# Self-attention: how the negated row peaks are formed, split into high and low parts, and handed to the tensor engine, with part of the work moved from the vector engine to the Pool engine

A Trainium2 kernel in raw Bass, reviewed for correctness before it was run.

## The reference

~~~python
import numpy as np
import jax
import jax.numpy as jnp
def _softmax(x, axis=-1):
    return jax.nn.softmax(x, axis=axis)
def _gelu(x):
    return jax.nn.gelu(x, approximate=True)
def _silu(x):
    return jax.nn.silu(x)
def _sigmoid(x):
    return jax.nn.sigmoid(x)
def _layernorm(x, axis=-1, eps=1e-05):
    m = jnp.mean(x, axis=axis, keepdims=True)
    v = jnp.var(x, axis=axis, keepdims=True)
    return (x - m) / jnp.sqrt(v + eps)
def _scatter_add(tgt, idx, src, axis=0):
    return tgt.at[idx].add(src)
def _segment_sum(src, seg, n):
    return jax.ops.segment_sum(src, seg, n)
kernel_name = 'mk_pixart_seq_d2_seqx_r2_ecfdef'
def setup_inputs(seed: int=0):
    np.random.seed(seed)
    _w = jnp.asarray
    def _rec_inputs():
        import jax
        import jax.numpy as jnp
        _rk = jax.random.key(seed)
        x = -0.0003929 + 0.9999 * jax.random.normal(jax.random.fold_in(_rk, 1), (2, 2048, 512), jnp.float32)
        _lenS = 2048 - jax.random.randint(jax.random.fold_in(_rk, 7), (2,), 0, max(1, 2048 // 4) + 1, jnp.int32)
        _lenS2 = 77 - jax.random.randint(jax.random.fold_in(_rk, 8), (2,), 0, max(1, 77 // 4) + 1, jnp.int32)
        _ctx_1024P = jax.random.normal(jax.random.fold_in(_rk, 11), (2, 16, 512), jnp.float32)
        _ctx_1024c = jax.random.dirichlet(jax.random.fold_in(_rk, 511), 0.3 * jnp.ones((16,), jnp.float32), (2, 77))
        _ctx_1024t = jnp.einsum('bsk,bkd->bsd', _ctx_1024c, _ctx_1024P)
        _ctx_1024t = _ctx_1024t * jax.lax.rsqrt(jnp.mean(jnp.square(_ctx_1024t)) + 1e-12) * 0.953939
        ctx_1024 = -1.39393e-06 + 0.999914 * (_ctx_1024t + 0.3 * jax.random.normal(jax.random.fold_in(_rk, 611), (2, 77, 512), jnp.float32))
        cond_1024 = -0.00920427 + 1.00102 * jax.random.normal(jax.random.fold_in(_rk, 12), (2, 512), jnp.float32)
        return (x, ctx_1024, cond_1024)
    x, ctx_1024, cond_1024 = _rec_inputs()
    def _L0_xcond_setup():
        import jax, jax.numpy as jnp
        import numpy as np
        EPS = 1e-05
        def _ada_ln(x, c, W_ss, b_ss):
            mu = jnp.mean(x, axis=-1, keepdims=True)
            var = jnp.mean((x - mu) ** 2, axis=-1, keepdims=True)
            h = (x - mu) / jnp.sqrt(var + EPS)
            ss = jax.nn.silu(c) @ W_ss + b_ss
            scale, bias = jnp.split(ss, 2, axis=-1)
            return (1.0 + scale)[:, None, :] * h + bias[:, None, :]
        key = jax.random.key(seed)
        ks = jax.random.split(key, 12)
        B, Lq, Lkv, H = (8, 1024, 256, 512)
        s = 0.02
        return {'x_q': jax.random.normal(ks[0], (B, Lq, H), jnp.float32), 'x_kv': jax.random.normal(ks[1], (B, Lkv, H), jnp.float32), 't_vec': jax.random.normal(ks[2], (B, H), jnp.float32), 'Wq': jax.random.normal(ks[3], (H, H), jnp.float32) * s, 'bq': jnp.zeros((H,), jnp.float32), 'Wkv': jax.random.normal(ks[4], (H, 2 * H), jnp.float32) * s, 'bkv': jnp.zeros((2 * H,), jnp.float32), 'Wp': jax.random.normal(ks[5], (H, H), jnp.float32) * s, 'bp': jnp.zeros((H,), jnp.float32), 'Wss_q': jax.random.normal(ks[6], (H, 2 * H), jnp.float32) * s, 'bss_q': jnp.zeros((2 * H,), jnp.float32), 'Wss_kv': jax.random.normal(ks[7], (H, 2 * H), jnp.float32) * s, 'bss_kv': jnp.zeros((2 * H,), jnp.float32)}
    _L0_xcond_all = _L0_xcond_setup()
    _L0_xcond_in = {k: v for k, v in _L0_xcond_all.items() if k in ('Wq', 'bq', 'Wkv', 'bkv', 'Wp', 'bp', 'Wss_q', 'bss_q', 'Wss_kv', 'bss_kv')}
    del _L0_xcond_all
    def _L1_xcond_setup():
        import jax, jax.numpy as jnp
        import numpy as np
        EPS = 1e-06
        H = 16
        def layer_norm(x, gamma=None, beta=None):
            x32 = x.astype(jnp.float32)
            mu = jnp.mean(x32, axis=-1, keepdims=True)
            var = jnp.var(x32, axis=-1, keepdims=True)
            y = (x32 - mu) * jax.lax.rsqrt(var + EPS)
            if gamma is not None:
                y = y * gamma + beta
            return y.astype(x.dtype)
        def mha(q, k, v):
            B, Nq, C = q.shape
            d = C // H
            qh = q.reshape(B, Nq, H, d)
            kh = k.reshape(B, k.shape[1], H, d)
            vh = v.reshape(B, v.shape[1], H, d)
            scores = jnp.einsum('bqhd,bkhd->bhqk', qh, kh) / jnp.sqrt(jnp.asarray(d, q.dtype))
            attn = jax.nn.softmax(scores, axis=-1)
            out = jnp.einsum('bhqk,bkhd->bqhd', attn, vh)
            return out.reshape(B, Nq, C)
        key = jax.random.key(seed)
        ks = jax.random.split(key, 24)
        B, N, C, M, Cc = (4, 1024, 512, 512, 512)
        hid = 4 * C
        s = 0.02
        return {'x': jax.random.normal(ks[0], (B, N, C), jnp.float32), 'mod': jax.random.normal(ks[1], (B, C), jnp.float32), 'context': jax.random.normal(ks[2], (B, M, Cc), jnp.float32), 'ada_w': jax.random.normal(ks[3], (C, 6 * C), jnp.float32) * s, 'ada_b': jnp.zeros((6 * C,), jnp.float32), 'qkv_w': jax.random.normal(ks[4], (C, 3 * C), jnp.float32) * s, 'qkv_b': jnp.zeros((3 * C,), jnp.float32), 'self_o_w': jax.random.normal(ks[5], (C, C), jnp.float32) * s, 'self_o_b': jnp.zeros((C,), jnp.float32), 'norm2_g': jnp.ones((C,), jnp.float32), 'norm2_b': jnp.zeros((C,), jnp.float32), 'q_w': jax.random.normal(ks[6], (C, C), jnp.float32) * s, 'q_b': jnp.zeros((C,), jnp.float32), 'kv_w': jax.random.normal(ks[7], (Cc, 2 * C), jnp.float32) * s, 'kv_b': jnp.zeros((2 * C,), jnp.float32), 'cross_o_w': jax.random.normal(ks[8], (C, C), jnp.float32) * s, 'cross_o_b': jnp.zeros((C,), jnp.float32), 'mlp_w1': jax.random.normal(ks[9], (C, hid), jnp.float32) * s, 'mlp_b1': jnp.zeros((hid,), jnp.float32), 'mlp_w2': jax.random.normal(ks[10], (hid, C), jnp.float32) * s, 'mlp_b2': jnp.zeros((C,), jnp.float32)}
    _L1_xcond_all = _L1_xcond_setup()
    _L1_xcond_in = {k: v for k, v in _L1_xcond_all.items() if k in ('ada_w', 'ada_b', 'qkv_w', 'qkv_b', 'self_o_w', 'self_o_b', 'norm2_g', 'norm2_b', 'q_w', 'q_b', 'kv_w', 'kv_b', 'cross_o_w', 'cross_o_b', 'mlp_w1', 'mlp_b1', 'mlp_w2', 'mlp_b2')}
    del _L1_xcond_all
    return {'x': x, 'ctx_1024': ctx_1024, 'cond_1024': cond_1024, 'L0_xcond_Wq': _L0_xcond_in['Wq'], 'L0_xcond_bq': _L0_xcond_in['bq'], 'L0_xcond_Wkv': _L0_xcond_in['Wkv'], 'L0_xcond_bkv': _L0_xcond_in['bkv'], 'L0_xcond_Wp': _L0_xcond_in['Wp'], 'L0_xcond_bp': _L0_xcond_in['bp'], 'L0_xcond_Wss_q': _L0_xcond_in['Wss_q'], 'L0_xcond_bss_q': _L0_xcond_in['bss_q'], 'L0_xcond_Wss_kv': _L0_xcond_in['Wss_kv'], 'L0_xcond_bss_kv': _L0_xcond_in['bss_kv'], 'L1_xcond_ada_w': _L1_xcond_in['ada_w'], 'L1_xcond_ada_b': _L1_xcond_in['ada_b'], 'L1_xcond_qkv_w': _L1_xcond_in['qkv_w'], 'L1_xcond_qkv_b': _L1_xcond_in['qkv_b'], 'L1_xcond_self_o_w': _L1_xcond_in['self_o_w'], 'L1_xcond_self_o_b': _L1_xcond_in['self_o_b'], 'L1_xcond_norm2_g': _L1_xcond_in['norm2_g'], 'L1_xcond_norm2_b': _L1_xcond_in['norm2_b'], 'L1_xcond_q_w': _L1_xcond_in['q_w'], 'L1_xcond_q_b': _L1_xcond_in['q_b'], 'L1_xcond_kv_w': _L1_xcond_in['kv_w'], 'L1_xcond_kv_b': _L1_xcond_in['kv_b'], 'L1_xcond_cross_o_w': _L1_xcond_in['cross_o_w'], 'L1_xcond_cross_o_b': _L1_xcond_in['cross_o_b'], 'L1_xcond_mlp_w1': _L1_xcond_in['mlp_w1'], 'L1_xcond_mlp_b1': _L1_xcond_in['mlp_b1'], 'L1_xcond_mlp_w2': _L1_xcond_in['mlp_w2'], 'L1_xcond_mlp_b2': _L1_xcond_in['mlp_b2']}
def reference(x, ctx_1024, cond_1024, L0_xcond_Wq, L0_xcond_bq, L0_xcond_Wkv, L0_xcond_bkv, L0_xcond_Wp, L0_xcond_bp, L0_xcond_Wss_q, L0_xcond_bss_q, L0_xcond_Wss_kv, L0_xcond_bss_kv, L1_xcond_ada_w, L1_xcond_ada_b, L1_xcond_qkv_w, L1_xcond_qkv_b, L1_xcond_self_o_w, L1_xcond_self_o_b, L1_xcond_norm2_g, L1_xcond_norm2_b, L1_xcond_q_w, L1_xcond_q_b, L1_xcond_kv_w, L1_xcond_kv_b, L1_xcond_cross_o_w, L1_xcond_cross_o_b, L1_xcond_mlp_w1, L1_xcond_mlp_b1, L1_xcond_mlp_w2, L1_xcond_mlp_b2):
    import jax
    import jax.numpy as jnp
    def _L0_xcond_ref(x_q, x_kv, t_vec, Wq, bq, Wkv, bkv, Wp, bp, Wss_q, bss_q, Wss_kv, bss_kv):
        import jax, jax.numpy as jnp
        import numpy as np
        EPS = 1e-05
        def _ada_ln(x, c, W_ss, b_ss):
            mu = jnp.mean(x, axis=-1, keepdims=True)
            var = jnp.mean((x - mu) ** 2, axis=-1, keepdims=True)
            h = (x - mu) / jnp.sqrt(var + EPS)
            ss = jax.nn.silu(c) @ W_ss + b_ss
            scale, bias = jnp.split(ss, 2, axis=-1)
            return (1.0 + scale)[:, None, :] * h + bias[:, None, :]
        B, Lq, H = x_q.shape
        Lkv = x_kv.shape[1]
        nh = 16
        dh = H // nh
        xq = _ada_ln(x_q, t_vec, Wss_q, bss_q)
        xkv = _ada_ln(x_kv, t_vec, Wss_kv, bss_kv)
        q = (xq @ Wq + bq).reshape(B, Lq, nh, dh)
        kv = (xkv @ Wkv + bkv).reshape(B, Lkv, 2, nh, dh)
        k = kv[:, :, 0]
        v = kv[:, :, 1]
        scores = jnp.einsum('bqhd,bkhd->bhqk', q, k) / jnp.sqrt(jnp.float32(dh))
        attn = jax.nn.softmax(scores, axis=-1)
        out = jnp.einsum('bhqk,bkhd->bqhd', attn, v).reshape(B, Lq, H)
        return x_q + (out @ Wp + bp)
    def _L1_xcond_ref(x, mod, context, ada_w, ada_b, qkv_w, qkv_b, self_o_w, self_o_b, norm2_g, norm2_b, q_w, q_b, kv_w, kv_b, cross_o_w, cross_o_b, mlp_w1, mlp_b1, mlp_w2, mlp_b2):
        import jax, jax.numpy as jnp
        import numpy as np
        EPS = 1e-06
        H = 16
        def layer_norm(x, gamma=None, beta=None):
            x32 = x.astype(jnp.float32)
            mu = jnp.mean(x32, axis=-1, keepdims=True)
            var = jnp.var(x32, axis=-1, keepdims=True)
            y = (x32 - mu) * jax.lax.rsqrt(var + EPS)
            if gamma is not None:
                y = y * gamma + beta
            return y.astype(x.dtype)
        def mha(q, k, v):
            B, Nq, C = q.shape
            d = C // H
            qh = q.reshape(B, Nq, H, d)
            kh = k.reshape(B, k.shape[1], H, d)
            vh = v.reshape(B, v.shape[1], H, d)
            scores = jnp.einsum('bqhd,bkhd->bhqk', qh, kh) / jnp.sqrt(jnp.asarray(d, q.dtype))
            attn = jax.nn.softmax(scores, axis=-1)
            out = jnp.einsum('bhqk,bkhd->bqhd', attn, vh)
            return out.reshape(B, Nq, C)
        C = x.shape[-1]
        m = jax.nn.silu(mod) @ ada_w + ada_b
        shift_msa, scale_msa, gate_msa, shift_mlp, scale_mlp, gate_mlp = [c[:, None, :] for c in jnp.split(m, 6, axis=-1)]
        h = layer_norm(x)
        h = h * (1.0 + scale_msa) + shift_msa
        qkv = h @ qkv_w + qkv_b
        q, k, v = jnp.split(qkv, 3, axis=-1)
        h = mha(q, k, v) @ self_o_w + self_o_b
        x = x + h * gate_msa
        h = layer_norm(x, norm2_g, norm2_b)
        q = h @ q_w + q_b
        kv = context @ kv_w + kv_b
        k, v = jnp.split(kv, 2, axis=-1)
        h = mha(q, k, v) @ cross_o_w + cross_o_b
        x = x + h
        h = layer_norm(x)
        h = h * (1.0 + scale_mlp) + shift_mlp
        h = jax.nn.gelu(h @ mlp_w1 + mlp_b1) @ mlp_w2 + mlp_b2
        x = x + h * gate_mlp
        return x
    x = _L0_xcond_ref(x, ctx_1024, cond_1024, L0_xcond_Wq, L0_xcond_bq, L0_xcond_Wkv, L0_xcond_bkv, L0_xcond_Wp, L0_xcond_bp, L0_xcond_Wss_q, L0_xcond_bss_q, L0_xcond_Wss_kv, L0_xcond_bss_kv)
    x = _L1_xcond_ref(x, cond_1024, ctx_1024, L1_xcond_ada_w, L1_xcond_ada_b, L1_xcond_qkv_w, L1_xcond_qkv_b, L1_xcond_self_o_w, L1_xcond_self_o_b, L1_xcond_norm2_g, L1_xcond_norm2_b, L1_xcond_q_w, L1_xcond_q_b, L1_xcond_kv_w, L1_xcond_kv_b, L1_xcond_cross_o_w, L1_xcond_cross_o_b, L1_xcond_mlp_w1, L1_xcond_mlp_b1, L1_xcond_mlp_w2, L1_xcond_mlp_b2)
    return x
_drawn_inputs = setup_inputs
def setup_inputs(seed=0):
    import zlib
    import numpy as np
    out = dict(_drawn_inputs(seed))
    spreads = {'L0_xcond_bq': (0.0, 2.0),
     'L0_xcond_bkv': (0.0, 0.1),
     'L0_xcond_bp': (0.0, 0.1),
     'L0_xcond_bss_q': (0.0, 0.8),
     'L0_xcond_bss_kv': (0.0, 0.343),
     'L1_xcond_ada_b': (0.0, 0.1),
     'L1_xcond_qkv_b': (0.0, 0.606),
     'L1_xcond_self_o_b': (0.0, 0.28),
     'L1_xcond_norm2_g': (1.0, 0.6),
     'L1_xcond_norm2_b': (0.0, 0.8),
     'L1_xcond_q_b': (0.0, 2.0),
     'L1_xcond_kv_b': (0.0, 0.1),
     'L1_xcond_cross_o_b': (0.0, 0.1),
     'L1_xcond_mlp_b1': (0.0, 0.545),
     'L1_xcond_mlp_b2': (0.0, 0.276)}
    factors = {'L0_xcond_Wq': 6.137, 'L0_xcond_Wss_q': 8.0, 'L1_xcond_qkv_w': 2.687, 'L1_xcond_q_w': 6.68}
    for name, (base, spread) in spreads.items():
        noise = np.random.default_rng([zlib.crc32(name.encode()), seed]).standard_normal(out[name].shape)
        drawn = base * np.exp(spread * noise) if base else spread * noise
        out[name] = jnp.asarray(drawn.astype(out[name].dtype))
    for name, factor in factors.items():
        out[name] = (out[name] * factor).astype(out[name].dtype)
    return out
~~~

## The kernel before

This version passed the check below.

Parts that the change does not touch are left out, as marked.

~~~python
from contextlib import ExitStack
import numpy as np
import concourse.bass as bass
from concourse import mybir
F32 = mybir.dt.float32
F32R = mybir.dt.float32r
ALU = mybir.AluOpType
ACT = mybir.ActivationFunctionType
AX = mybir.AxisListType
P = 128
B, T, C = 2, 2048, 512
S = 77
HEADS, DH = 16, 32
HID = 4 * C
KT = C // P
HT = HID // P
W = 512
CHUNKS = T // W
TT = W // P
GH = P // DH
GROUPS = HEADS // GH
SCALE = DH ** -0.5
PARTS = [(0, 0), (0, 1), (1, 0)]
DMA = 16
MODS = (2 + 2 + 6 + 1) * KT
# ... lines 26 to 29 left out
class Weights:
    def __init__(self, nc, ctx, name, shape):
        self.raw = ctx.enter_context(nc.sbuf_tensor(name, [P] + shape, F32))
# ... lines 33 to 36 left out
def conditioning(nc, d, mod, gates, kv, preload):
    NS, NA = 2 * C // P, 6 * C // P
    with nc.cleanup_on_exit(), ExitStack() as ctx:
        sb = lambda n, s, t=F32: ctx.enter_context(nc.sbuf_tensor("cn_" + n, s, t))
        sem = lambda n: nc.alloc_semaphore("cn_" + n)
        ps = ctx.enter_context(nc.psum_tensor("cn_ps", [P, 8, W], F32))
# ... lines 43 to 75 left out
        SMALL = 15
        GROUPS_OF_MODS = [(0, [0, 1, 2, 3]), (4, [0, 1, 2, 3]), (8, [0, 1])]
# ... lines 78 to 250 left out
class Split:
    def __init__(self, nc, ctx, name, shape):
        self.hi = ctx.enter_context(nc.sbuf_tensor(name + "_hi", [P] + shape, F32R))
        self.raw = ctx.enter_context(nc.sbuf_tensor(name, [P] + shape, F32))
        self.lo = nc.alloc_sbuf_tensor_at(name + "_lo", [P] + shape, F32R, offset=nc.sbuf_base - 4 * int(np.prod(shape)))
def cross_pass(nc, d, name, x_in, x_out, own, k_in, v_in, q_mid, norm_q, norm_u, q_bias, b_out, u_out, raw, preload):
    N = B * CHUNKS
    G = GROUPS
    UNITS = GROUPS * TT
    KE = S + 1
    NW = raw.raw.shape[1]
    W_Q, W_O = NW - 2, NW - 1
    XR = 3
    HR = GH
    UR = 4 if own is None else 3
    place = lambda n: (n // CHUNKS, n % CHUNKS)
    has = lambda n: 0 <= n < N
    SLOTS = range(-2, N + 3)
    if own is None:
        PROJECTIONS = (("out", -1, 0), ("out", -1, 1), ("out", -1, 2), ("out", -1, 3), ("query", 1, 0), ("query", 1, 1), ("query", 1, 2), ("query", 1, 3))
        TURNS = ((2, -2, 2), (2, -2, 3), (1, 1, 0), (1, 1, 1), (1, 1, 2), (1, 1, 3), (2, -1, 0), (2, -1, 1))
    else:
        PROJECTIONS = (("own", 1, 1), ("own", 1, 2), ("own", 1, 3), ("out", -1, 0), ("out", -1, 1), ("out", -1, 2), ("out", -1, 3), ("query", 1, 0), ("query", 1, 1), ("query", 1, 2), ("query", 1, 3), ("own", 2, 0))
        TURNS = ((2, -2, 2), (2, -2, 3), (1, 1, 0), (1, 1, 1), (1, 1, 2), (1, 1, 3), (2, -1, 0), (2, -1, 1))
# ... lines 275 to 278 left out
    with nc.cleanup_on_exit(), ExitStack() as ctx:
        sb = lambda n, s, t=F32: ctx.enter_context(nc.sbuf_tensor(f"{name}_{n}", s, t))
        sem = lambda n: nc.alloc_semaphore(f"{name}_{n}")
        sm = ctx.enter_context(nc.psum_tensor(name + "_sm", [P, 2, W], F32))
        tr = ctx.enter_context(nc.psum_tensor(name + "_tr", [P, 2, W], F32))
        acc = ctx.enter_context(nc.psum_tensor(name + "_acc", [P, W], F32))
        pp = ctx.enter_context(nc.psum_tensor(name + "_pp", [P, 2, W], F32))
        pt = ctx.enter_context(nc.psum_tensor(name + "_pt", [P, W], F32))
# ... lines 287 to 339 left out
        def _(sp):
# ... lines 341 to 448 left out
            for r in range(XR):
                sp.wait_ge(x_stored[r], DMA * len(range(r, N, XR)))
            for r in range(UR):
                sp.wait_ge(u_stored[r], 2 * DMA * len(range(r, N * KT, UR)))
            sp.wait_ge(preloaded, DMA * len(preload))
        @block.tensor
        def _(pe):
# ... lines 456 to 512 left out
            def turn_weights(n, head):
# ... lines 514 to 516 left out
                for qt in range(TT):
                    if h == 0:
                        pe.wait_ge(norm_done, n * UNITS + g * TT + qt + 1)
                    mm = pe.transpose(tr[0:S, number % 2, qt * P:(qt + 1) * P], e[:, (n * G + g) % 2, qt, h, 0:S], ident[:])
                mm.then_inc(tr_done, 1)
# ... lines 522 to 530 left out
            def slot(m):
# ... lines 532 to 615 left out
                else:
# ... lines 617 to 708 left out
                    if has(m - 1):
                        turn(2, m - 1, 1)
            pe.wait_ge(small_in, DMA * len(small))
            for m in SLOTS:
                slot(m)
# ... lines 714 to 977 left out
        def _(dve):
            def unit_max(n, u):
                unit = n * UNITS + u
                dve.wait_ge(sm_done, unit + 1)
                src = sm[:, unit % 2, 0:GH * KE].rearrange("p (h k) -> p h k", k=KE)[:, :, 0:S]
                dve.tensor_reduce(top[:, unit % 4], src, AX.X, ALU.max).then_inc(top_done, 1)
            def unit_sub(n, u):
                unit = n * UNITS + u
                dve.wait_ge(top_done, unit + 1)
                src = sm[:, unit % 2, 0:GH * KE].rearrange("p (h k) -> p h k", k=KE)[:, :, 0:S]
                dve.tensor_tensor(src, src, top[:, unit % 4].unsqueeze(2).to_broadcast([P, GH, S]), ALU.subtract).then_inc(sub_done, 1)
            def inverse_sums(n, g):
                number = n * G + g
                dve.wait_ge(exp_done, (number + 1) * TT)
                if number >= 2:
                    dve.wait_ge(norm_done, (number - 1) * TT)
                dve.tensor_reduce(esum[:, number % 2], e[:, number % 2, :, :, 0:S], AX.X, ALU.add).then_inc(sum_done, 1)
                dve.wait_ge(sum_done, number + 1)
                dve.reciprocal(inv[:, number % 2], esum[:, number % 2]).then_inc(inv_done, 1)
            def out_rest(n, g):
                dve.wait_ge(os_hi, n * G + g + 1)
                dve.tensor_tensor(os_[:, 1, g], acc[:], os_[:, 0, g].bitcast(F32), ALU.subtract).then_inc(os_lo, 1)
            def query_rest(n, t):
                dve.wait_ge(q_hi, n * KT + t + 1)
                dve.scalar_tensor_tensor(out=qo[:, t % 2, 1], in0=bank("query", n, t), scalar=qb[:, t:t + 1],
                                         in1=qo[:, t % 2, 0].bitcast(F32), op0=ALU.add, op1=ALU.subtract).then_inc(taken["query"], 1)
            def add_out(n, tt):
                dve.wait_ge(biased, n + 1)
                dve.wait_ge(projected["out"], n * TT + tt + 1)
                dve.tensor_tensor(x[:, n % XR, tt], bank("out", n, tt), x[:, n % XR, tt], ALU.add).then_inc(taken["out"], 1)
            def add_own(n, tt):
                dve.wait_ge(own_biased, n + 1)
                dve.wait_ge(projected["own"], n * TT + tt + 1)
                dve.tensor_tensor(x[:, n % XR, tt], bank("own", n, tt), x[:, n % XR, tt], ALU.add).then_inc(taken["own"], 1)
            def statistics(which, n, tt):
                if which == 2:
# ... lines 1014 to 1027 left out
            def refine(which, n):
# ... lines 1029 to 1032 left out
                dve.wait_ge(root_done[k], n + 1)
                dve.tensor_tensor(rs[:, k], rt[:, k], rt[:, k], ALU.mult).then_inc(rs_step[k], 1)
                dve.wait_ge(rs_step[k], step + 1)
                dve.scalar_tensor_tensor(out=rs[:, k], in0=mv[:, k, :, 1], scalar=eps, in1=rs[:, k], op0=ALU.add, op1=ALU.mult).then_inc(rs_step[k], 1)
                dve.wait_ge(rs_step[k], step + 2)
                dve.tensor_scalar(rs[:, k], rs[:, k], -0.5, 1.5, ALU.mult, ALU.add).then_inc(rs_step[k], 1)
                dve.wait_ge(rs_step[k], step + 3)
                last = dve.tensor_tensor(rs[:, k], rs[:, k], rt[:, k], ALU.mult)
# ... lines 1041 to 1045 left out
            def gate_weights(b):
                if b:
                    dve.wait_ge(w_again, DMA)
                dve.tensor_tensor(raw.raw[:, 0], raw.raw[:, 0], grow[:, b].unsqueeze(1).to_broadcast([P, KT, C]), ALU.mult).then_inc(gated, 1)
            def weights_rest(k, count):
                dve.wait_ge(w_hi, count)
                dve.scalar_tensor_tensor(out=raw.lo[:, k], in0=raw.raw[:, k], scalar=SCALE if k == W_Q else 1.0, in1=w_part_hi[:, k].bitcast(F32),
                                         op0=ALU.mult, op1=ALU.subtract).then_inc(w_lo, 1)
            def slot(m):
                if own is None:
# ... lines 1056 to 1245 left out
            dve.memset(eps_col[:, 1:2], norm_u[0]).then_inc(eps_set, 1)
            dve.wait_ge(small_in, DMA * len(small))
            dve.tensor_scalar(qb[:], qb[:], SCALE, None, ALU.mult).then_inc(qb_scaled, 1)
            dve.wait_ge(qb_scaled, 1)
            if own is not None:
# ... lines 1251 to 1259 left out
        def _(pool):
            def normalise(n, tt):
# ... lines 1262 to 1267 left out
                pool.tensor_scalar(xn[:, tt], x[:, n % XR, tt], mv[:, 1, tt, 0:1], rs[:, 1, tt:tt + 1],
                                   ALU.subtract, ALU.mult).then_inc(xn_done[1], 1)
            def add_row(n):
                pool.wait_ge(xn_done[0], (n + 1) * TT)
# ... lines 1272 to 1279 left out
            def own_rest(n, t):
                pool.wait_ge(own_hi, n * KT + t + 1)
                pool.tensor_tensor(oi.lo[:, t], oi.raw[:, t], oi.hi[:, t].bitcast(F32), ALU.subtract).then_inc(own_lo, 1)
            def rest(which, n, t):
                pool.wait_ge(turn_read[which], n * KT + t + 1)
                part, r = (us, t) if which == 1 else (ut, (n * KT + t) % UR)
                pool.tensor_tensor(part.lo[:, r], part.raw[:, r], part.hi[:, r].bitcast(F32), ALU.subtract).then_inc(u_lo[which - 1], 1)
            def shares(n, g):
                number = n * G + g
                pool.wait_ge(inv_done, number + 1)
                for qt in range(TT):
                    pool.tensor_tensor(e[:, number % 2, qt, :, 0:S], e[:, number % 2, qt, :, 0:S],
                                       inv[:, number % 2, qt].unsqueeze(2).to_broadcast([P, GH, S]), ALU.mult).then_inc(norm_done, 1)
            def slot(m):
                if own is None:
# ... lines 1295 to 1318 left out
                else:
# ... lines 1320 to 1351 left out
                    if has(m + 1):
                        add_row(m + 1)
            pool.wait_ge(small_in, DMA * len(small))
            if own is not None:
                pool.tensor_tensor(brow[:], brow[:], grow[:], ALU.mult).then_inc(rows_done, 1)
                pool.wait_ge(rows_done, 1)
            for m in SLOTS:
                slot(m)
def dense_pass(nc, d, name, u_in, heads, values, raw):
    N = B * CHUNKS
    NM = KT * len(heads)
    TILES = NM + TT
    RING = 4
    place = lambda n: (n // CHUNKS, n % CHUNKS)
    with nc.cleanup_on_exit(), ExitStack() as ctx:
        sb = lambda n, s, t=F32: ctx.enter_context(nc.sbuf_tensor(f"{name}_{n}", s, t))
        sem = lambda n: nc.alloc_semaphore(f"{name}_{n}")
        pp = ctx.enter_context(nc.psum_tensor(name + "_pp", [P, RING, W], F32))
# ... lines 1370 to 1382 left out
        def _(sp):
# ... lines 1384 to 1396 left out
            for n in range(N):
                b, i = place(n)
                for t in range(TILES):
                    sp.wait_ge(freed, n * TILES + t + 1)
                    if t < NM:
                        sp.dma_start(heads[t // KT][1][:, b, t % KT * P:(t % KT + 1) * P, i * W:(i + 1) * W].rearrange("s p w -> p s w"),
                                     out[:, t % RING].bitcast(F32)).then_inc(out_stored[t % RING], DMA)
                    else:
                        sp.dma_start(values[1][b, i * W + (t - NM) * P:i * W + (t - NM + 1) * P], vout[:, t % 2]).then_inc(v_stored[t % 2], DMA)
                if n + 2 < N:
                    load_u(n + 2)
            for r in range(RING):
                sp.wait_ge(out_stored[r], DMA * (N * NM // RING))
            for r in range(2):
                sp.wait_ge(v_stored[r], DMA * (N * TT // 2))
        @block.tensor
        def _(pe):
            w = lambda k, part: raw.lo[:, k] if part else w_part_hi[:, k]
            for n in range(N):
                pe.wait_ge(u_loaded[n % 2], 2 * DMA * (n // 2 + 1))
                for t in range(TILES):
# ... lines 1418 to 1420 left out
                    if number >= RING:
                        pe.wait_ge(freed, number - RING + 1)
                    for k in range(KT):
                        for s, (pm, pw) in enumerate(PARTS):
# ... lines 1425 to 1432 left out
        def _(act):
            for k in range(len(heads) + 1):
                act.activation(w_part_hi[:, k], raw.raw[:, k], ACT.Copy).then_inc(w_hi, 1)
            act.wait_ge(small_in, DMA * (len(heads) + 1))
            for n in range(N):
                for t in range(NM):
                    act.wait_ge(done, n * TILES + t + 1)
                    if n * NM + t >= RING:
                        act.wait_ge(out_stored[t % RING], DMA * ((n * NM + t) // RING))
                    act.activation(out[:, t % RING, 0], pp[:, (n * TILES + t) % RING], ACT.Identity, bias=pbias[:, t:t + 1]).then_inc(hi_done, 1)
        @block.vector
        def _(dve):
            for k in range(len(heads) + 1):
                dve.wait_ge(w_hi, k + 1)
                dve.tensor_tensor(raw.lo[:, k], raw.raw[:, k], w_part_hi[:, k].bitcast(F32), ALU.subtract).then_inc(w_lo, 1)
            dve.wait_ge(small_in, DMA * (len(heads) + 1))
            for n in range(N):
                for t in range(TILES):
                    bank = pp[:, (n * TILES + t) % RING]
                    if t < NM:
                        dve.wait_ge(hi_done, n * NM + t + 1)
                        dve.scalar_tensor_tensor(out=out[:, t % RING, 1], in0=bank, scalar=pbias[:, t:t + 1],
                                                 in1=out[:, t % RING, 0].bitcast(F32), op0=ALU.add, op1=ALU.subtract).then_inc(freed, 1)
                    else:
                        dve.wait_ge(done, n * TILES + t + 1)
                        if n * TT + t - NM >= 2:
                            dve.wait_ge(v_stored[t % 2], DMA * ((n * TT + t - NM) // 2))
                        dve.tensor_tensor(vout[:, t % 2], bank, vrow[:], ALU.add).then_inc(freed, 1)
def attention(nc, d, name, q_in, k_in, v_in, o_out, keys, preload):
    NKT = -(-keys // P)
    KR = keys // NKT
    KC = -(-keys // W)
    KW = keys // KC
    KE = KW + KW % 2
    if KC > 1:
        UNITS = [(h, [qt], kc) for h in range(GH) for qt in range(TT) for kc in range(KC)]
    else:
        UNITS = [(h, list(range(TT)), 0) for h in range(GH)]
    U = len(UNITS)
    QR = 4
    ER = 4
    POOLED = [t for t in range(NKT - 2) if t % 3 != 2] if NKT > 2 else []
    ADDS = max(len(POOLED) - 1, 0)
    STEPS = B * GROUPS * CHUNKS
    BODY = STEPS
    TURN_KT = max(NKT - 3, 0)
    TURN = GH * (TURN_KT + 1)
    HEAD = 14 if NKT > 1 else U
    TILES = GH * NKT + 1
    RING = 3
    LATE = 1 if NKT > 1 else 2
    DIVIDE_AT = (6, 8, 32) if NKT > 1 else range(4)
    SETUP = 2 + KW % 2
    with nc.cleanup_on_exit(), ExitStack() as ctx:
        sb = lambda n, s, t=F32: ctx.enter_context(nc.sbuf_tensor(f"{name}_{n}", s, t))
        sem = lambda n: nc.alloc_semaphore(f"{name}_{n}")
        sm = ctx.enter_context(nc.psum_tensor(name + "_sm", [P, RING, W], F32))
        st = ctx.enter_context(nc.psum_tensor(name + "_st", [P, RING, W], F32))
        acc = ctx.enter_context(nc.psum_tensor(name + "_acc", [P, 2, W], F32))
        ident = sb("ident", [P, P])
        mask = sb("mask", [P, GH])
        ones = sb("ones", [P, DH])
        q = sb("q", [P, QR, GH, W], F32R)
        k = sb("k", [P, 2, GH, KC * KE], F32R)
        v = sb("v", [P, 2, NKT, P])
        e = sb("e", [P, ER, GH, W])
        if POOLED:
            esum = sb("esum", [P, GH, W])
        peak = sb("peak", [P, U])
        top = sb("top", [P, GH * TT])
        neg_hi = sb("neg_hi", [P, GH * TT], F32R)
        neg = sb("neg", [P, TT, P])
        rows = sb("rows", [P, 2, W])
        sums = sb("sums", [P, 2, 2, W])
        den_t = sb("den_t", [P, W])
        inv = sb("inv", [P, W // DH])
        inv_b = sb("inv_b", [P, W])
        inv_t = sb("inv_t", [P, 2, W])
        o = sb("o", [P, 2, W])
        small_in, set_up, act_set_up, pool_set_up = sem("small_in"), sem("set_up"), sem("act_set_up"), sem("pool_set_up")
        q_loaded = [sem(f"q_loaded{r}") for r in range(QR)]
        rows_ready = [sem(f"rows_ready{r}") for r in range(QR)]
        k_loaded, v_loaded = [sem("k_loaded0"), sem("k_loaded1")], [sem("v_loaded0"), sem("v_loaded1")]
        unit_done, unit_read = sem("unit_done"), sem("unit_read")
        top_done, neg_done, neg_ready = sem("top_done"), sem("neg_done"), sem("neg_ready")
        score_done, score_read, tile_used, e_added = sem("score_done"), sem("score_read"), sem("tile_used"), sem("e_added")
        divided, acc_read, scaled, spread = sem("divided"), sem("acc_read"), sem("scaled"), sem("spread")
        DIVIDES = 3 if NKT > 1 else 4
        o_stored = [sem("o_stored0"), sem("o_stored1")]
        passed, preloaded = sem("passed"), sem("preloaded")
        block = ctx.enter_context(nc.Block())
        def exists(i, j):
            return not isinstance(i, int) or 0 <= BODY * i + j < STEPS
        def place(kt, h):
            return GH * kt + h + (GH * kt + h >= TURN)
        def number(i, j, p):
            return (BODY * i + j) * TILES + p + (p < TURN or exists(i, j + 1))
        def turned(i, j):
            return number(i, j - 1, TURN) if j else 0
        def bank_free(engine, i, j, p):
            near = p < 2 or (TURN < p <= TURN + RING and not exists(i, j + 1))
            engine.wait_ge(score_read, number(i, j, p) + near)
        def bank_of_unit(j, u):
            return (j % BODY + u) % RING
        def units_of_step(i, j):
            units = [(j + 1, u) for u in range(HEAD, U)] + [(j + 2, u) for u in range(HEAD)]
            return [(m, u) for m, u in units if exists(i, m)]
        def run(engine, step, first, late):
            for j in range(STEPS + late):
                step(0, j)
        @block.sync
        def _(sp):
            for dst, src in ((ident[:], d["ident"]), (mask[:], d["mask"])):
                sp.dma_start(dst, src).then_inc(small_in, DMA)
            for s in o_stored:
                sp.sem_inc(s, DMA)
            def load_q(i, j):
                for row, part in enumerate((0, 0, 1)):
                    src = q_in[part].rearrange("b (g h r) t -> (b g) r h t", g=GROUPS, h=GH)
                    sp.dma_start(q[row * DH:(row + 1) * DH, j % QR].bitcast(F32),
                                 src[2 * i + j // CHUNKS, :, :, j % CHUNKS * W:(j % CHUNKS + 1) * W]
                                 ).then_inc(q_loaded[j % QR], DMA)
            def load_k(i, g):
# ... lines 1556 to 1566 left out
            def store_o(i, j):
                sp.wait_ge(scaled, BODY * i + j + 3)
                sp.sem_inc(passed, 1)
                dst = o_out.rearrange("b (g p) t -> (b g) p t", p=P)
                sp.dma_start(dst[2 * i + j // CHUNKS, :, j % CHUNKS * W:(j % CHUNKS + 1) * W],
                             o[:, j % 2]).then_inc(o_stored[j % 2], DMA)
            def step(i, j):
                if exists(i, j - 1) and exists(i, j + QR - 1):
                    sp.wait_ge(score_done, (BODY * i + j) * TILES + 1)
                    sp.sem_inc(passed, 1)
                if exists(i, j + QR - 1):
                    load_q(i, j + QR - 1)
                if j % CHUNKS == 0 and exists(i, j + CHUNKS):
                    load_k(i, j // CHUNKS + 1)
                    if exists(i, j - 1):
                        sp.wait_ge(tile_used, (BODY * i + j) * NKT + ER)
                        sp.sem_inc(passed, 1)
                    load_v(i, j // CHUNKS + 1)
# ... lines 1585 to 1588 left out
                if 0 <= j - (BODY - QR) < len(preload):
                    sp.dma_start(*preload[j - (BODY - QR)]).then_inc(preloaded, DMA)
            load_q(0, 0)
            load_k(0, 0)
# ... lines 1593 to 1597 left out
            for s in o_stored:
                sp.wait_ge(s, DMA * (STEPS // 2 + 1))
            sp.wait_ge(preloaded, DMA * len(preload))
        @block.tensor
        def _(pe):
            def score_unit(i, j, u):
                n, g = BODY * i + j, j // CHUNKS
                h, tiles, kc = UNITS[u]
                if u == 0:
                    pe.wait_ge(q_loaded[j % QR], 3 * DMA * (BODY // QR * i + j // QR + 1))
                    if j % CHUNKS == 0:
                        pe.wait_ge(k_loaded[g % 2], 3 * DMA * (i + g // 2 + 1))
                pe.wait_ge(unit_read, n * U + u + (j % BODY == 0 and u < 2))
                for x, qt in enumerate(tiles):
                    mm = pe.matmul(sm[:, bank_of_unit(j, u), x * KE:(x + 1) * KE], q[0:3 * DH, j % QR, h, qt * P:(qt + 1) * P],
                                   k[0:3 * DH, g % 2, h, kc * KE:(kc + 1) * KE], start=True, stop=True)
                mm.then_inc(unit_done, 1)
            def turn_peaks(i, j):
                pe.wait_ge(neg_ready, 2 * (BODY * i + j + 1))
                if j:
                    bank_free(pe, i, j - 1, TURN)
                for qt in range(TT):
                    mm = pe.transpose(st[:, TURN % RING if j else 0, qt * P:(qt + 1) * P], neg[:, qt], ident[:])
                mm.then_inc(score_done, 1)
            def score_tile(i, j, kt, h):
                g = j // CHUNKS
                if kt == 0 and h == 0:
                    pe.wait_ge(rows_ready[j % QR], DMA * (BODY // QR * i + j // QR + 1))
                    if j % CHUNKS == 0:
                        pe.wait_ge(act_set_up, 1)
                        pe.wait_ge(pool_set_up, 1)
                bank_free(pe, i, j, place(kt, h))
                pe.matmul(st[0:KR, place(kt, h) % RING], k[:, g % 2, h, kt * P:kt * P + KR],
                          q[:, j % QR, h], start=True, stop=True).then_inc(score_done, 1)
            def weigh(i, j, kt):
                n, g = BODY * i + j, j // CHUNKS
                if kt == 0:
                    pe.wait_ge(acc_read, n + 1)
# ... lines 1636 to 1644 left out
            def add_up(i, j, kt):
# ... lines 1646 to 1649 left out
                if POOLED and kt == NKT - 1:
                    pe.wait_ge(e_added, (BODY * i + j + 1) * ADDS)
                    operands.append(esum)
                for x, operand in enumerate(operands):
# ... lines 1654 to 1685 left out
            pe.wait_ge(small_in, 2 * DMA)
            pe.wait_ge(set_up, SETUP)
            for u in range(U):
                score_unit(0, 0, u)
# ... lines 1690 to 1694 left out
        def _(act):
            def take_rows(i, j):
                if exists(i, j - 2):
                    act.wait_ge(rows_ready[(j - 2) % QR], DMA * (BODY // QR * i + (j - 2) // QR + 1))
                act.wait_ge(score_done, turned(i, j) + 1)
                act.activation(rows[3 * DH:P, j % 2], st[3 * DH:P, TURN % RING if j else 0], ACT.Copy).then_inc(score_read, 1)
            def exponentials(i, j, kt):
                n = BODY * i + j
                act.wait_ge(tile_used, n * NKT + kt + 1)
                before = (kt - ER) % NKT
                if before in POOLED and (kt >= ER or exists(i, j - 1)):
                    act.wait_ge(e_added, (n - (kt < ER)) * ADDS + max(POOLED.index(before), 1))
                for h in range(GH):
                    act.wait_ge(score_done, number(i, j, place(kt, h)) + 1)
# ... lines 1709 to 1728 left out
                    if NKT > 1 and kt == 0 and exists(i, j - 1):
                        fetch_sums(i, j - 1)
                    if kt == TURN_KT and exists(i, j + 1):
                        take_rows(i, j + 1)
            act.sem_inc(score_read, 2)
            act.sem_inc(acc_read, 1)
            act.wait_ge(small_in, 2 * DMA)
            act.activation(k[3 * DH:P, 0], mask[3 * DH:P].unsqueeze(2).to_broadcast([DH, GH, KC * KE]), ACT.Copy).then_inc(act_set_up, 1)
            take_rows(0, 0)
            run(act, step, LATE, 1)
        @block.vector
        def _(dve):
            def peak_of_unit(i, j, u):
                h, tiles, _ = UNITS[u]
                if u == 0 and exists(i, j - 1):
                    dve.wait_ge(neg_ready, 2 * (BODY * i + j))
                dve.wait_ge(unit_done, (BODY * i + j) * U + u + 1)
                src = sm[:, bank_of_unit(j, u), 0:len(tiles) * KE].rearrange("p (x k) -> p x k", k=KE)[:, :, 0:KW]
                dst = peak[:, u:u + 1] if KC > 1 else top[:, h * TT:(h + 1) * TT]
                dve.tensor_reduce(dst, src, AX.X, ALU.max).then_inc(unit_read, 1)
            def minus_peaks(i, j):
                n = BODY * i + j
                dve.wait_ge(unit_read, (n + 1) * U + 2)
                if KC > 1:
                    dve.tensor_reduce(top[:], peak[:].rearrange("p (x c) -> p x c", c=KC), AX.X, ALU.max).then_inc(top_done, 1)
                    dve.wait_ge(top_done, n + 1)
                dve.tensor_scalar(neg_hi[:], top[:], -1.0, None, ALU.mult).then_inc(neg_done, 1)
                dve.wait_ge(neg_done, n + 1)
                if exists(i, j - 1):
                    dve.wait_ge(score_done, turned(i, j - 1) + 1)
                by_head = lambda ap: ap.rearrange("p (h t) -> p h t", t=TT)
                parts = neg[:, :, 3 * DH:3 * DH + 2 * GH].rearrange("p t (h s) -> p h t s", s=2)
                dve.tensor_copy(parts[:, :, :, 0], by_head(neg_hi[:].bitcast(F32))).then_inc(neg_ready, 1)
                dve.scalar_tensor_tensor(out=parts[:, :, :, 1], in0=by_head(top[:]), scalar=-1.0, in1=by_head(neg_hi[:].bitcast(F32)),
                                         op0=ALU.mult, op1=ALU.subtract).then_inc(neg_ready, 1)
            def divide(i, j, part):
                n = BODY * i + j
                if part == 0:
                    dve.wait_ge(acc_read, n + 2)
                    ins = dve.transpose(den_t[:], sums[:, j % 2, 1])
                else:
                    dve.wait_ge(divided, DIVIDES * n + part)
                if part == 1:
                    ins = dve.reciprocal(inv[:], den_t[:].rearrange("p (c r) -> p c r", r=DH)[:, :, 0])
                if part == 2 and NKT == 1:
                    ins = dve.tensor_copy(inv_b[:].rearrange("p (c r) -> p c r", r=DH), inv[:].unsqueeze(2).to_broadcast([P, W // DH, DH]))
                if part == DIVIDES - 1:
                    if NKT > 1:
                        dve.wait_ge(spread, n + 1)
                    dve.wait_ge(scaled, n + 1)
                    ins = dve.transpose(inv_t[:, j % 2], inv_b[:])
                ins.then_inc(divided, 1)
            def step(i, j):
                units = units_of_step(i, j)
                for x in range(U):
                    if x < len(units):
                        m, u = units[x]
                        peak_of_unit(i, m, u)
                        if u == U - 1:
                            minus_peaks(i, m)
                    if x in DIVIDE_AT and exists(i, j - LATE):
                        divide(i, j - LATE, DIVIDE_AT.index(x))
            dve.sem_inc(unit_read, 2)
            dve.memset(ones[:], 1.0).then_inc(set_up, 1)
            dve.memset(neg[:], 0.0).then_inc(set_up, 1)
            if KE > KW:
                dve.memset(k[0:3 * DH, :, :, keys:].bitcast(F32), 0.0).then_inc(set_up, 1)
            dve.wait_ge(set_up, SETUP)
            for m, u in [(0, u) for u in range(U)] + [(1, u) for u in range(HEAD)]:
                peak_of_unit(0, m, u)
                if u == U - 1:
                    minus_peaks(0, m)
            run(dve, step, LATE, LATE)
        @block.gpsimd
        def _(pool):
            def add(i, j, x):
                n, slot = BODY * i + j, lambda x: (j * NKT + POOLED[x]) % ER
                pool.wait_ge(score_read, number(i, j, place(POOLED[x], GH - 1)) + 3)
                if x > 1:
                    pool.wait_ge(e_added, n * ADDS + x - 1)
                elif exists(i, j - 1):
                    pool.wait_ge(tile_used, n * NKT + ER)
                pool.tensor_tensor(esum[:], e[:, slot(0)] if x == 1 else esum[:], e[:, slot(x)], ALU.add).then_inc(e_added, 1)
            def scale(i, j):
                n = BODY * i + j
                pool.wait_ge(o_stored[j % 2], DMA * (BODY // 2 * i + j // 2 + 1))
                pool.wait_ge(divided, DIVIDES * (n + 1))
                pool.tensor_tensor(o[:, j % 2], sums[:, j % 2, 0], inv_t[:, j % 2], ALU.mult).then_inc(scaled, 1)
            def step(i, j):
                if POOLED and exists(i, j):
                    for x in range(1, 6):
                        add(i, j, x)
                if exists(i, j - LATE):
                    scale(i, j - LATE)
                if POOLED and exists(i, j):
                    for x in range(6, len(POOLED)):
                        add(i, j, x)
            pool.sem_inc(scaled, 2)
            pool.wait_ge(small_in, 2 * DMA)
            pool.tensor_copy(k[3 * DH:P, 1], mask[3 * DH:P].unsqueeze(2).to_broadcast([DH, GH, KC * KE])).then_inc(pool_set_up, 1)
            run(pool, step, LATE, LATE)
def mlp(nc, d, u_in, x_in, gate, out):
    with nc.cleanup_on_exit(), ExitStack() as ctx:
        raw1 = Weights(nc, ctx, "mlp_raw1", [KT, HID])
        raw2 = Weights(nc, ctx, "mlp_raw2", [HT, C])
        sb = lambda n, s, t=F32: ctx.enter_context(nc.sbuf_tensor("mlp_" + n, s, t))
        sem = lambda n: nc.alloc_semaphore("mlp_" + n)
        ph = ctx.enter_context(nc.psum_tensor("mlp_ph", [P, 4, W], F32))
        py = ctx.enter_context(nc.psum_tensor("mlp_py", [P, TT, W], F32))
        w1_hi = sb("w1_hi", [P, KT, HID], F32R)
        w2_hi = sb("w2_hi", [P, HT, C], F32R)
        w1, w2 = (w1_hi, raw1.lo), (w2_hi, raw2.lo)
        us = sb("us", [P, 2, 2, KT, W], F32R)
        x = sb("x", [P, TT, C])
        gelu = sb("gelu", [P, 2, W])
        gated = sb("gated", [P, 2, W])
# ... lines 1845 to 1861 left out
        NP = len(pieces)
        raw_in = [sem(f"raw_in{k}") for k in range(NP)]
        SMALL = 1 + 2 * B
# ... lines 1865 to 1956 left out
        def _(dve):
            dve.sem_inc(y_read, 1)
            for k, (hi, lo, raw, _) in enumerate(pieces[:2]):
                dve.wait_ge(w_hi, k + 1)
                dve.tensor_tensor(lo, raw, hi.bitcast(F32), ALU.subtract).then_inc(w_lo, 1)
            dve.wait_ge(small_in, DMA * SMALL)
            with dve.Fori(0, CHUNKS) as i:
                for b in range(B):
                    n = 2 * i + b
                    for m in range(HT):
# ... lines 1967 to 1969 left out
                        dve.wait_ge(g_hi, n * HT + m + 1)
                        dve.tensor_tensor(gs[:, m % 2, 1], gelu[:, m % 2], gs[:, m % 2, 0].bitcast(F32), ALU.subtract).then_inc(g_lo, 1)
                    dve.wait_ge(used, (n + 1) * HT + 2)
                    dve.wait_ge(biased, n + 1)
                    for tt in range(TT):
                        dve.tensor_tensor(gated[:, tt % 2], py[:, tt], grow[:, b], ALU.mult).then_inc(y_read, 1)
                        dve.wait_ge(y_read, n * TT + tt + 2)
                        dve.tensor_tensor(x[:, tt], x[:, tt], gated[:, tt % 2], ALU.add).then_inc(x_ready, 1)
        @block.gpsimd
        def _(pool):
            for k, (hi, lo, raw, _) in enumerate(pieces[2:]):
                pool.wait_ge(raw_in[2 + k], DMA)
                pool.tensor_copy(hi, raw).then_inc(late_hi, 1)
                pool.wait_ge(late_hi, k + 1)
                pool.tensor_tensor(lo, raw, hi.bitcast(F32), ALU.subtract).then_inc(late_lo, 1)
            pool.wait_ge(small_in, DMA * SMALL)
            pool.tensor_tensor(brow[:], brow[:], grow[:], ALU.mult).then_inc(rows_done, 1)
            pool.wait_ge(rows_done, 1)
            with pool.Fori(0, CHUNKS) as i:
                for b in range(B):
                    pool.wait_ge(x_loaded, DMA * (2 * i + b + 1))
                    pool.tensor_tensor(x[:], x[:], brow[:, b].unsqueeze(1).to_broadcast([P, TT, C]), ALU.add).then_inc(biased, 1)
def build(nc, d, out):
    def dram(name, shape, t=F32):
        return nc.dram_tensor("s_" + name, shape, t, kind="Internal").ap()
# ... lines 1995 to 2005 left out
    with nc.sbuf_tensor("mod", [P, MODS, B], F32) as mod:
# ... lines 2007 to 2023 left out
def kernel(**inputs):
# ... lines 2025 to 2032 left out
    d = {k[3:]: nc.dram_tensor(k, a.shape, mybir.dt.from_np(a.dtype), kind="ExternalInput").ap() for k, a in arrays.items()}
    out = nc.dram_tensor("out", (B, T, C), F32, kind="ExternalOutput").ap()
# ... lines 2035 to 2038 left out
~~~

## The change

The change shortens the vector engine's chain that turns per-unit score maxima into the two-part negative peak. Two `tensor_reduce` calls with `negate=True` now read `peak` directly. One writes the rounded high part straight into the F32R tile `neg`, and the other writes the exact negative peak into `minus`. The Pool engine then subtracts the two to get the low part, between its `esum` additions, and a new semaphore, `neg_lo_ready`, releases the transpose on the tensor engine.

~~~diff
--- before.py
+++ after.py
@@ -1498,11 +1498,10 @@
         e = sb("e", [P, ER, GH, W])
         if POOLED:
             esum = sb("esum", [P, GH, W])
         peak = sb("peak", [P, U])
-        top = sb("top", [P, GH * TT])
-        neg_hi = sb("neg_hi", [P, GH * TT], F32R)
-        neg = sb("neg", [P, TT, P])
+        minus = sb("minus", [P, GH, TT])
+        neg = sb("neg", [P, TT, P], F32R)
         rows = sb("rows", [P, 2, W])
         sums = sb("sums", [P, 2, 2, W])
         den_t = sb("den_t", [P, W])
         inv = sb("inv", [P, W // DH])
@@ -1513,9 +1512,9 @@
         q_loaded = [sem(f"q_loaded{r}") for r in range(QR)]
         rows_ready = [sem(f"rows_ready{r}") for r in range(QR)]
         k_loaded, v_loaded = [sem("k_loaded0"), sem("k_loaded1")], [sem("v_loaded0"), sem("v_loaded1")]
         unit_done, unit_read = sem("unit_done"), sem("unit_read")
-        top_done, neg_done, neg_ready = sem("top_done"), sem("neg_done"), sem("neg_ready")
+        neg_hi_ready, minus_ready, neg_lo_ready = sem("neg_hi_ready"), sem("minus_ready"), sem("neg_lo_ready")
         score_done, score_read, tile_used, e_added = sem("score_done"), sem("score_read"), sem("tile_used"), sem("e_added")
         divided, acc_read, scaled, spread = sem("divided"), sem("acc_read"), sem("scaled"), sem("spread")
         DIVIDES = 3 if NKT > 1 else 4
         o_stored = [sem("o_stored0"), sem("o_stored1")]
@@ -1536,8 +1535,10 @@
             return (j % BODY + u) % RING
         def units_of_step(i, j):
             units = [(j + 1, u) for u in range(HEAD, U)] + [(j + 2, u) for u in range(HEAD)]
             return [(m, u) for m, u in units if exists(i, m)]
+        def neg_part(x):
+            return neg[:, :, 3 * DH:3 * DH + 2 * GH].rearrange("p t (h s) -> p h t s", s=2)[:, :, :, x]
         def run(engine, step, first, late):
             for j in range(STEPS + late):
                 step(0, j)
         @block.sync
@@ -1612,13 +1613,13 @@
                     mm = pe.matmul(sm[:, bank_of_unit(j, u), x * KE:(x + 1) * KE], q[0:3 * DH, j % QR, h, qt * P:(qt + 1) * P],
                                    k[0:3 * DH, g % 2, h, kc * KE:(kc + 1) * KE], start=True, stop=True)
                 mm.then_inc(unit_done, 1)
             def turn_peaks(i, j):
-                pe.wait_ge(neg_ready, 2 * (BODY * i + j + 1))
+                pe.wait_ge(neg_lo_ready, BODY * i + j + 1)
                 if j:
                     bank_free(pe, i, j - 1, TURN)
                 for qt in range(TT):
-                    mm = pe.transpose(st[:, TURN % RING if j else 0, qt * P:(qt + 1) * P], neg[:, qt], ident[:])
+                    mm = pe.transpose(st[:, TURN % RING if j else 0, qt * P:(qt + 1) * P], neg[:, qt].bitcast(F32), ident[:])
                 mm.then_inc(score_done, 1)
             def score_tile(i, j, kt, h):
                 g = j // CHUNKS
                 if kt == 0 and h == 0:
@@ -1740,28 +1741,21 @@
         def _(dve):
             def peak_of_unit(i, j, u):
                 h, tiles, _ = UNITS[u]
                 if u == 0 and exists(i, j - 1):
-                    dve.wait_ge(neg_ready, 2 * (BODY * i + j))
+                    dve.wait_ge(minus_ready, BODY * i + j)
                 dve.wait_ge(unit_done, (BODY * i + j) * U + u + 1)
                 src = sm[:, bank_of_unit(j, u), 0:len(tiles) * KE].rearrange("p (x k) -> p x k", k=KE)[:, :, 0:KW]
-                dst = peak[:, u:u + 1] if KC > 1 else top[:, h * TT:(h + 1) * TT]
+                dst = peak[:, u:u + 1]
                 dve.tensor_reduce(dst, src, AX.X, ALU.max).then_inc(unit_read, 1)
             def minus_peaks(i, j):
                 n = BODY * i + j
                 dve.wait_ge(unit_read, (n + 1) * U + 2)
-                if KC > 1:
-                    dve.tensor_reduce(top[:], peak[:].rearrange("p (x c) -> p x c", c=KC), AX.X, ALU.max).then_inc(top_done, 1)
-                    dve.wait_ge(top_done, n + 1)
-                dve.tensor_scalar(neg_hi[:], top[:], -1.0, None, ALU.mult).then_inc(neg_done, 1)
-                dve.wait_ge(neg_done, n + 1)
                 if exists(i, j - 1):
                     dve.wait_ge(score_done, turned(i, j - 1) + 1)
-                by_head = lambda ap: ap.rearrange("p (h t) -> p h t", t=TT)
-                parts = neg[:, :, 3 * DH:3 * DH + 2 * GH].rearrange("p t (h s) -> p h t s", s=2)
-                dve.tensor_copy(parts[:, :, :, 0], by_head(neg_hi[:].bitcast(F32))).then_inc(neg_ready, 1)
-                dve.scalar_tensor_tensor(out=parts[:, :, :, 1], in0=by_head(top[:]), scalar=-1.0, in1=by_head(neg_hi[:].bitcast(F32)),
-                                         op0=ALU.mult, op1=ALU.subtract).then_inc(neg_ready, 1)
+                peaks = peak[:].rearrange("p (h t c) -> p h t c", h=GH, c=KC)
+                dve.tensor_reduce(neg_part(0), peaks, AX.X, ALU.max, negate=True).then_inc(neg_hi_ready, 1)
+                dve.tensor_reduce(minus[:], peaks, AX.X, ALU.max, negate=True).then_inc(minus_ready, 1)
             def divide(i, j, part):
                 n = BODY * i + j
                 if part == 0:
                     dve.wait_ge(acc_read, n + 2)
@@ -1789,9 +1783,9 @@
                     if x in DIVIDE_AT and exists(i, j - LATE):
                         divide(i, j - LATE, DIVIDE_AT.index(x))
             dve.sem_inc(unit_read, 2)
             dve.memset(ones[:], 1.0).then_inc(set_up, 1)
-            dve.memset(neg[:], 0.0).then_inc(set_up, 1)
+            dve.memset(neg[:].bitcast(F32), 0.0).then_inc(set_up, 1)
             if KE > KW:
                 dve.memset(k[0:3 * DH, :, :, keys:].bitcast(F32), 0.0).then_inc(set_up, 1)
             dve.wait_ge(set_up, SETUP)
             for m, u in [(0, u) for u in range(U)] + [(1, u) for u in range(HEAD)]:
@@ -1808,8 +1802,13 @@
                     pool.wait_ge(e_added, n * ADDS + x - 1)
                 elif exists(i, j - 1):
                     pool.wait_ge(tile_used, n * NKT + ER)
                 pool.tensor_tensor(esum[:], e[:, slot(0)] if x == 1 else esum[:], e[:, slot(x)], ALU.add).then_inc(e_added, 1)
+            def lower_parts(i, j):
+                n = BODY * i + j
+                pool.wait_ge(neg_hi_ready, n + 1)
+                pool.wait_ge(minus_ready, n + 1)
+                pool.tensor_tensor(neg_part(1).bitcast(F32), minus[:], neg_part(0).bitcast(F32), ALU.subtract).then_inc(neg_lo_ready, 1)
             def scale(i, j):
                 n = BODY * i + j
                 pool.wait_ge(o_stored[j % 2], DMA * (BODY // 2 * i + j // 2 + 1))
                 pool.wait_ge(divided, DIVIDES * (n + 1))
@@ -1820,13 +1819,20 @@
                         add(i, j, x)
                 if exists(i, j - LATE):
                     scale(i, j - LATE)
                 if POOLED and exists(i, j):
-                    for x in range(6, len(POOLED)):
+                    for x in range(6, 8):
+                        add(i, j, x)
+                if exists(i, j + 1):
+                    lower_parts(i, j + 1)
+                if POOLED and exists(i, j):
+                    for x in range(8, len(POOLED)):
                         add(i, j, x)
             pool.sem_inc(scaled, 2)
             pool.wait_ge(small_in, 2 * DMA)
             pool.tensor_copy(k[3 * DH:P, 1], mask[3 * DH:P].unsqueeze(2).to_broadcast([DH, GH, KC * KE])).then_inc(pool_set_up, 1)
+            pool.wait_ge(pool_set_up, 1)
+            lower_parts(0, 0)
             run(pool, step, LATE, LATE)
 def mlp(nc, d, u_in, x_in, gate, out):
     with nc.cleanup_on_exit(), ExitStack() as ctx:
         raw1 = Weights(nc, ctx, "mlp_raw1", [KT, HID])
~~~

## The check

The check is the build for the chip, then a run in the instruction-level simulator with its race detector on. The run must end, and the outputs must be finite and agree with the reference within bounds. The ways it can end:

A. it passes
B. a data race: two accesses to the same memory (SBUF, PSUM or DRAM) that nothing orders, a PSUM bank conflict among them
C. a semaphore race: a wait that different increments can meet, or an increment or clear that is not ordered with a wait and can change what the wait sees
D. deadlock or hang: instructions wait on each other for ever, whether the build finds the cycle, the simulator stops, or the run times out
E. NaN or inf turns up in an output or on the way
F. wrong values: finite, but they differ from the reference by more than the check allows
G. a read of memory that was never written or still holds another tile's data, or an access out of bounds
H. the build refuses the kernel: no space, an operand or instruction that the hardware rules do not allow, or a check of the builder such as low-precision accumulation
I. the chip stops the program with an error

## The review, before the run

The sizes assume `attention` runs with keys = 2048. Then NKT=16, KC=4, U=64, HEAD=14, TURN=56, TILES=65, STEPS=32, `POOLED` is 0,1,3,4,6,7,9,10,12,13 and ADDS=9.

**Deadlock from the new Pool dependency.** Pool step j now runs adds 1–5, `scale(j-1)`, adds 6–7, `lower_parts(j+1)`, then adds 8–9.
- `lower_parts(j+1)` needs `minus_peaks(j+1)`, which the vector engine issues at x=49 of step j, after unit (j+1, 63). It is needed by `turn_peaks(j+1)` at position 56.
- Before that turn, ACT runs kt up to 13. kt=13 reuses the slot of tile 9 (index 6), so it needs add 6. kt=14 needs add 7. Both precede `lower_parts`.
- Adds 8 and 9 release kt=0 and kt=1 of the next step and the last `add_up`, all after the turn.
- Add 7 waits for the exponentials of tile 10, place 43, which is before the turn.
- `scale(j-1)` needs `divide` part 2 at x=32, before x=49. No cycle is found.

**Semaphore counts.** `neg_hi_ready` and `minus_ready` rise once per step, on the vector engine only. `neg_lo_ready` rises on Pool only: once in the prologue, then for j+1 while `exists(i, j + 1)`, 32 in all. `turn_peaks(j)` waits for j+1. Unit (m, 0) waits `minus_ready >= m`, met by `minus_peaks(0..m-1)`. Each semaphore has one producer, and no count can run ahead, because `minus_peaks(m)` waits for the previous turn.

**`peak`.** Writes are ordered before both reduces by `dve.wait_ge(unit_read, (n + 1) * U + 2)`. The next overwrite waits on `minus_ready`, raised by the second reduce. The first reduce also reads `peak` and is earlier on the same in-order engine. `mlp` already relies on this ordering for `gated`.

**`neg` and `minus`.** `minus_peaks(m)` waits for `score_done` of the turn at m-1. That turn waited for `neg_lo_ready`, which follows Pool's reads of `minus` and `neg_part(0)`. One chain therefore covers the overwrite of the high part, of `minus`, and of what PE read. Pool's write of the low part follows `neg_hi_ready`, so it also follows that turn. PE waits only for `neg_lo_ready`, but Pool waited on both vector semaphores first. The whole of `neg` is zeroed, and the vector engine waits `set_up` before its first reduce.

**Layout.** `UNITS` is ordered h, qt, kc, so `"p (h t c) -> p h t c"` is the right split. The reduce over X gives [P, 4, 4]. `neg_part(x)` is [P, h, t] with steps 2 and 128, the same view as the old `parts`. A four-dimensional reduce input already occurs in `inverse_sums`.

**Numerics.** The old low part was -top - neg_hi, and the new one is `minus - neg_part(0)`, the same quantity. An error in the shift would be common to a whole softmax row and would cancel in the normalisation.

**Hardware rules.** Pool reads and writes only SBUF here. Each vector reduce has one input, so the quadrant hang described in the Trainium skill's "VectorE: DVE Perf Modes" page cannot arise from it. The transpose still sees F32 through `neg[:, qt].bitcast(F32)`.

**KC == 1.** The branch for few keys is gone: `peak[:, u:u+1]` would not fit a unit of four query tiles. A call with 77 keys would fail at build. `cross_pass` contains its own softmax for the short context, so such a call is unlikely.

**Least trusted place.** `dve.tensor_reduce(neg_part(0), peaks, AX.X, ALU.max, negate=True)` writes an F32R output from a reduction. The shown code has F32R outputs from elementwise vector instructions but none from a reduce. A builder check on low-precision reduction could object. The type is four bytes wide and a maximum accumulates no rounding, so refusal is not the likely result. The `bitcast` on a strided view keeps the element size and should be harmless.

Chances: A 81%, B 3%, C 1%, D 2%, E 1%, F 2%, G 1%, H 8%, I 1%.

Forecast: A

## The result

The version passed the check. It also gave the right result on a Trainium2 chip.

## An earlier try

An earlier version of this change failed with a data race:

~~~text
RaceCondition: Serialization hazard (Pool instruction with Q7 core 0 reading SBUF partitions 96-111 then Pool instruction with Q7 core 6 reading SBUF partitions 96-111): the earlier instruction is Pool instruction #262 and engine Pool is only synchronized with Pool instructions through #261 when the current instruction issues; two Q7 cores both reading, or both writing, the same 16 SBUF partitions at the same time can corrupt data and hang the Pool engine (seen on trn2 hardware). Make the Pool engine wait for the earlier instruction's completion before it issues the current one.
Earlier instruction:
I-30577 :  PL TensorCopy wait:S[a2_small_in]>=32 out=[dt.float32r@a2_k_set+1581056:[[16384, 32], [1, 8192]]] in=[dt.float32@a2_mask_set+384:[[4, 32], [1, 4], [0, 2048]]]  update:S[a2_pool_set_up]++1
Current instruction:
I-30580 :  PL TensorTensor wait:S[a2_minus_ready]>=1 out=[dt.float32@a2_neg_set+97:[[512, 128], [2, 4], [128, 4]]] in=[dt.float32@a2_minus_set:[[16, 128], [1, 16]], dt.float32@a2_neg_set+96:[[512, 128], [2, 4], [128, 4]]] op=AluOpType.subtract  update:S[a2_neg_lo_ready]++1
~~~

From that version to this one:

~~~diff
--- before.py
+++ after.py
@@ -1824,18 +1824,19 @@
                         add(i, j, x)
                 if exists(i, j + 1):
                     lower_parts(i, j + 1)
                 if POOLED and exists(i, j):
                     for x in range(8, len(POOLED)):
                         add(i, j, x)
             pool.sem_inc(scaled, 2)
             pool.wait_ge(small_in, 2 * DMA)
             pool.tensor_copy(k[3 * DH:P, 1], mask[3 * DH:P].unsqueeze(2).to_broadcast([DH, GH, KC * KE])).then_inc(pool_set_up, 1)
+            pool.wait_ge(pool_set_up, 1)
             lower_parts(0, 0)
             run(pool, step, LATE, LATE)
 def mlp(nc, d, u_in, x_in, gate, out):
     with nc.cleanup_on_exit(), ExitStack() as ctx:
         raw1 = Weights(nc, ctx, "mlp_raw1", [KT, HID])
         raw2 = Weights(nc, ctx, "mlp_raw2", [HT, C])
         sb = lambda n, s, t=F32: ctx.enter_context(nc.sbuf_tensor("mlp_" + n, s, t))
         sem = lambda n: nc.alloc_semaphore("mlp_" + n)
         ph = ctx.enter_context(nc.psum_tensor("mlp_ph", [P, 4, W], F32))
~~~

## Why

The earlier try decides which place was most dangerous.

**Pool after Pool at start-up.** The set-up copy `pool.tensor_copy(k[3 * DH:P, 1], mask[3 * DH:P]...)` touches 32 partitions from 96. The tool message has Q7 core 0 reading partitions 96-111 for it. `lower_parts(0, 0)` covers all 128 partitions, and the message has core 6 reading 96-111.

These are two cores on the same partitions in consecutive Pool instructions. The tensors differ (`mask` against `neg` and `minus`), so no data dependency is involved. The Trainium skill's "GPSIMD Engine Reference" says that consecutive Pool instructions do not hold the cores back from one another.

The waits inside `lower_parts` do not help. `neg_hi_ready` and `minus_ready` come from the vector engine, which waits on the tensor engine's score units, and `score_unit` as printed has no wait on `pool_set_up`. The detector agreed: Pool was synchronised "only" through #261 when #262 was the copy. The line `pool.wait_ge(pool_set_up, 1)` closes this, and it is the only difference between the failing try and the passing version.

The old kernel did not need that line. Its first Pool instruction after the copy was `add(0, 0, 1)`, which waits on `score_read`. That count follows score tiles, and the first of them runs `pe.wait_ge(pool_set_up, 1)`. Placing `lower_parts(0, 0)` ahead of the loop bypassed that indirect order.

**Pool after Pool inside the loop.** `add`, `scale` and `lower_parts` all cover 128 partitions from 0, so each core stays on its own sixteen.

**Reuse of `neg` and `minus`.** Before overwriting them the vector engine runs `dve.wait_ge(score_done, turned(i, j - 1) + 1)`. The turn behind that count waited on `neg_lo_ready`, raised by Pool after it read both. If the transpose had waited only on `minus_ready`, it could have read the low part before Pool wrote it (not run).

**Reuse of `peak`.** Unit 0 of the next step waits for `minus_ready`, raised by the second reduce. The first reduce reads `peak` earlier on the same engine.

**Counts.** `neg_lo_ready` rises once in the prologue and once for each of j = 0..30, since `exists(i, j + 1)` fails at j = 31. That makes 32, and `turn_peaks(31)` waits for 32.

**Progress.** The vector engine issues `minus_peaks(j+1)` at x = 49, after the last divide at x = 32. `lower_parts(j+1)` follows adds 6 and 7 on Pool. ACT needs add 6 for kt = 13, before the turn, so the Pool order meets the need. Putting `lower_parts` ahead of add 6 would make that add wait for the new peaks and might stall the ring; this was not run, and the tensor engine's interleaving is left out above.

**Layout and numbers.** The tool message prints offsets 96 and 97 with steps 2 over four heads and 128 over four query tiles, which matches `neg_part`, while `minus` is 16 contiguous values. The low part is the exact negative maximum minus the stored high part, as before.

The evidence does not settle how a reduce rounds into F32R, only that the outputs agreed. It gives no timing.

## On a chip

A Trainium2 run gave the right result, so for this case little is left open beyond overlaps that one run may not have hit. The tool message says that the kind of hazard found at start-up in the earlier try was seen on trn2 hardware and can corrupt data and hang the Pool engine, so the added wait matters on the chip too.

## The review in hindsight

The letter was right. The steps that carried it were the single chain through `neg_lo_ready` covering `neg` and `minus`, the count of 32, and the check that adds 6 and 7 precede `lower_parts(j+1)`.

There is a real gap. The review never mentions `pool.wait_ge(pool_set_up, 1)`, although the diff adds it, and it gives no argument about the Q7 cores when one Pool instruction follows another. On Pool, its "Hardware rules" paragraph stops at "Pool reads and writes only SBUF here." The earlier try, without that line, failed there as a race, and nothing in the review would have told the two versions apart.

The code showed the hazard: a copy starting at partition 96, followed by a 128-partition instruction whose own two waits, traced back, do not reach that copy. The 3% given to B was therefore not earned by tracing that spot.

The place named as least trusted, the F32R output of `tensor_reduce`, turned out to be accepted.

## What to carry to other kernels

When an instruction is added to the Pool engine, look at the Pool instructions before and after it that may still be in flight with it. If two of them cover different partition ranges, different Q7 cores can reach the same sixteen partitions, and program order does not separate them even when the tensors are unrelated. Follow each wait of the later instruction back to see whether it implies completion of the earlier one; if it does not, wait on the earlier one's own semaphore. Moving work ahead of a loop can remove an order that used to come indirectly through other engines.
